# A change to a kernel

A Trainium2 kernel in raw Bass. Each change is traced through the code before it is run; then its result is given, and at the end why.

## The inputs

The reference program's inputs, by name, type and shape:

~~~text
L0_attn_x: float32 [4, 2048, 512]
L0_attn_wq: float32 [512, 512]
L0_attn_wk: float32 [512, 512]
L0_attn_wv: float32 [512, 512]
L0_attn_wo: float32 [512, 512]
L0_ffn_W_r: float32 [512, 512]
L0_ffn_W_k: float32 [512, 512]
L0_ffn_W_v: float32 [512, 512]
L0_ffn_mu_r: float32 [512]
L0_ffn_mu_k: float32 [512]
~~~

## The kernel

This version passes the check below. Parts that the changes do not touch are left out, as marked.

~~~python
from contextlib import ExitStack
import numpy as np
import concourse.bass as bass
from concourse import mybir
F32 = mybir.dt.float32
F32R = mybir.dt.float32r
ALU = mybir.AluOpType
ACT = mybir.ActivationFunctionType
AX_X = mybir.AxisListType.X
P = 128
C = 512
KB = C // P
H = 16
D = C // H
HG = P // D
G = H // HG
UNROLL = 4
T = 512
J = T // P
LN_EPS = 1e-5
DEN_EPS = 1e-6
class BlockNorm:
    def __init__(self, ctx, nc, sem):
        def sb(name, shape):
            return ctx.enter_context(nc.sbuf_tensor(name, shape, F32))
        self.nc = nc
        self.eye = sb("eye_sb", [P, P])
        self.power, self.epsilon, self.three_halves = sb("power", [P, J]), sb("epsilon", [P, J]), sb("three_halves", [P, J])
        self.x1 = [sb(f"x1_sb{i}", [P, J, C]) for i in range(2)]
        self.stats, self.mean_var = sb("f_stats", [P, J, 6]), sb("f_mean_var", [P, J, 2])
        self.rstd, self.xn = sb("f_rstd", [P, 4, J]), sb("f_xn", [P, J, C])
        self.x1_loaded = [sem(f"x1_loaded{i}") for i in range(2)]
        self.stats_done, self.meanvar_ready = sem("f_stats_done"), sem("f_meanvar_ready")
        self.rstd_step, self.rstd_ready, self.xn_ready = sem("f_rstd_step"), sem("f_rstd_ready"), sem("f_xn_ready")
    def statistics(self, dve, slot, loads):
        dve.wait_ge(self.x1_loaded[slot], loads)
        for j in range(J):
            last = self.nc.vector.bn_stats(self.stats[:, j, :], self.x1[slot][:, j, :])
        last.then_inc(self.stats_done, 1)
    def mean_and_variance(self):
        for j in range(J):
            last = self.nc.vector.bn_aggr(self.mean_var[:, j, :], self.stats[:, j, :])
        last.then_inc(self.meanvar_ready, 1)
    def normalize(self, dve, slot, count):
        dve.wait_ge(self.rstd_ready, count)
        for j in range(J):
            last = self.nc.vector.tensor_scalar(self.xn[:, j, :], self.x1[slot][:, j, :], self.mean_var[:, j, 0:1],
                                                self.rstd[:, 3, j:j + 1], ALU.subtract, ALU.mult)
        last.then_inc(self.xn_ready, 1)
    def inverse_deviation(self, pool, count):
        pool.wait_ge(self.meanvar_ready, count)
        inverse_square_root(self.nc, pool, self.mean_var[:, :, 1], [self.rstd[:, i, :] for i in range(4)],
                            self.power[:], self.epsilon[:], self.three_halves[:], self.rstd_step, self.rstd_ready, count)
def inverse_square_root(nc, pool, variance, columns, power, epsilon, three_halves, step, done, count):
    var, y, t, result = columns
    nc.gpsimd.tensor_tensor(var, variance, epsilon, ALU.add).then_inc(step, 1)
    pool.wait_ge(step, 6 * count - 5)
    nc.gpsimd.tensor_tensor(y, var, power, ALU.pow).then_inc(step, 1)
    pool.wait_ge(step, 6 * count - 4)
    nc.gpsimd.tensor_tensor(t, y, y, ALU.mult).then_inc(step, 1)
    pool.wait_ge(step, 6 * count - 3)
    nc.gpsimd.tensor_tensor(t, t, var, ALU.mult).then_inc(step, 1)
    pool.wait_ge(step, 6 * count - 2)
    nc.gpsimd.tensor_tensor(t, t, power, ALU.mult).then_inc(step, 1)
    pool.wait_ge(step, 6 * count - 1)
    nc.gpsimd.tensor_tensor(t, t, three_halves, ALU.add).then_inc(step, 1)
    pool.wait_ge(step, 6 * count)
    nc.gpsimd.tensor_tensor(result, t, y, ALU.mult).then_inc(done, 1)
def attention_phase(nc, sem, norm, x, wq, wk, wv, wo, tables, mask, tri, eye, x1_dram, ffn_raw, ffn_w):
    B, L, _ = x.shape
    tiles = B * L // P
# ... lines 72 to 77 left out
    with ExitStack() as ctx:
        def sb(name, shape, dt=F32):
            return ctx.enter_context(nc.sbuf_tensor(name, shape, dt))
        def bank(name):
            return ctx.enter_context(nc.psum_tensor(name, [P, 512], F32))
# ... lines 83 to 85 left out
        WK, WQ, WV, WO = range(4)
# ... lines 87 to 90 left out
        zeros_r = sb("zeros_r", [P, C], F32R)
        x_sb = [sb(f"x_sb{u}", [P, C]) for u in range(UNROLL)]
        stats = [sb(f"stats{u}", [P, 6]) for u in range(2)]
        mean_var = [sb(f"mean_var{u}", [P, 2]) for u in range(2)]
        rstd = [sb(f"rstd{u}", [P, 4]) for u in range(2)]
        xn = sb("xn", [P, C])
        xnT_hi = [sb(f"xnT_hi{u}", [P, KB, P], F32R) for u in range(2)]
        xnT_lo = [sb(f"xnT_lo{u}", [P, KB, P], F32R) for u in range(2)]
        k_cos, k_sin, k_sum = sb("k_cos", [P, C]), sb("k_sin", [P, C]), sb("k_sum", [P, C])
        q_cos, q_sin, q_sum = sb("q_cos", [P, C]), sb("q_sin", [P, C]), sb("q_sum", [P, C])
        k_nat = [sb(f"k_nat{u}", [P, C]) for u in range(2)]
        k_hi, k_lo = sb("k_hi", [P, C], F32R), sb("k_lo", [P, C], F32R)
        q_nat, q_norm, v_nat = sb("q_nat", [P, C]), sb("q_norm", [P, C]), sb("v_nat", [P, C])
        prod = sb("prod", [P, C])
        den = sb("den", [P, 3, H])
        kT_hi, kT_lo = sb("kT_hi", [P, G, P], F32R), sb("kT_lo", [P, G, P], F32R)
        qT = sb("qT", [P, G, P])
        qx_hi, qx_lo = sb("qx_hi", [P, G, HG, P], F32R), sb("qx_lo", [P, G, HG, P], F32R)
        probs = sb("probs", [P, G, HG * P])
        state = sb("state", [P, G, P])
        oT_hi, oT_lo = sb("oT_hi", [P, G, P], F32R), sb("oT_lo", [P, G, P], F32R)
        bank0, bank1, bank2, bank3 = bank("bank0"), bank("bank1"), bank("bank2"), bank("bank3")
        bank4, bank5, kcum, kv = bank("bank4"), bank("bank5"), bank("kcum"), bank("kv")
        xnT_ps, outT_ps = bank0, bank0
        attn_ps = bank1
        kT_ps, qT_ps = bank2, bank5
        k_ps, v_ps, q_ps = bank3, bank3, bank4
        score_ps = [bank0, bank1, bank2, bank5]
        consts_loaded, table_loaded, ffn_loaded = sem("consts_loaded"), sem("table_loaded"), sem("ffn_loaded")
        w_loaded = [sem(f"w_loaded{i}") for i in range(4)]
        w_hi_ready, w_lo_ready = sem("w_hi_ready"), sem("w_lo_ready")
        tri_ready, consts_set, zeros_set = sem("tri_ready"), sem("consts_set"), sem("zeros_set")
        x_loaded = [sem(f"x_loaded{u}") for u in range(UNROLL)]
        x1_stored = [sem(f"x1_stored{u}") for u in range(UNROLL)]
        stats_done, meanvar_ready, rstd_ready = sem("stats_done"), sem("meanvar_ready"), sem("rstd_ready")
        rstd_step = sem("rstd_step")
        xn_ready = sem("xn_ready")
        xnT_in_psum, xnT_hi_ready, xnT_ready = sem("xnT_in_psum"), sem("xnT_hi_ready"), sem("xnT_ready")
        k_in_psum, q_in_psum, v_in_psum = sem("k_in_psum"), sem("q_in_psum"), sem("v_in_psum")
        k_rotated, q_rotated = sem("k_rotated"), sem("q_rotated")
        k_summed, q_summed = sem("k_summed"), sem("q_summed")
        k_ready, k_hi_ready, k_split, k_split_used = sem("k_ready"), sem("k_hi_ready"), sem("k_split"), sem("k_split_used")
        q_ready, v_ready = sem("q_ready"), sem("v_ready")
        kcum_ready, kcum_used = sem("kcum_ready"), sem("kcum_used")
        den_summed, den_guarded, den_inverted, q_normed = sem("den_summed"), sem("den_guarded"), sem("den_inverted"), sem("q_normed")
        kT_in_psum, kT_hi_ready, kT_ready = sem("kT_in_psum"), sem("kT_hi_ready"), sem("kT_ready")
        qT_in_psum, qx_ready = sem("qT_in_psum"), sem("qx_ready")
        qx_hi_ready = [sem(f"qx_hi_ready{q}") for q in range(HG)]
        kv_ready, state_ready = sem("kv_ready"), sem("state_ready")
        scores_ready = [sem(f"scores_ready{g}") for g in range(G)]
        scores_free = [sem(f"scores_free{g}") for g in range(G)]
        outT_in_psum, oT_hi_ready, oT_ready = sem("outT_in_psum"), sem("oT_hi_ready"), sem("oT_ready")
        attn_ready, x1_ready = sem("attn_ready"), sem("x1_ready")
        block = ctx.enter_context(nc.Block())
        def heads(ap):
            return ap.rearrange("p (h d) -> p h d", d=D)
        raw = [ffn_raw[0][:, :, :], ffn_raw[1][:, :, :], ffn_raw[2][:, :, :], probs[:, :, :]]
        def split3(psum, lhs_hi, lhs_lo, rhs_hi, rhs_lo, start, stop):
            nc.tensor.matmul(psum, lhs_hi, rhs_hi, start=start, stop=False)
            nc.tensor.matmul(psum, lhs_lo, rhs_hi, start=False, stop=False)
            return nc.tensor.matmul(psum, lhs_hi, rhs_lo, start=False, stop=stop)
        @block.sync
        def _(sp):
            for u in range(2):
                sp.dma_start(x_sb[u][:], x_tiles[u, :, :]).then_inc(x_loaded[u], 16)
            sp.dma_start(raw[WK], w_dram[WK].rearrange("(k p) n -> p k n", p=P)).then_inc(w_loaded[WK], 16)
            for dst, src in ((eye_sb, eye), (tri_sb, tri), (mask_sb, mask)):
# ... lines 158 to 168 left out
            def store(tile, turn, u):
                sp.wait_ge(x1_ready, tile + 2)
                sp.dma_start(x1_tiles[bass.ds(tile, 1), :, :].rearrange("o p c -> (o p) c"),
                             x_sb[u][:]).then_inc(x1_stored[u], 16)
                sp.wait_ge(x1_stored[u], 16 * turn + 16)
            def turns(first, last):
                with sp.Fori(first, last) as turn:
                    for u in range(UNROLL):
                        tile = turn * UNROLL + u
                        store(tile, turn, u)
                        sp.dma_start(x_sb[u][:], x_tiles[bass.ds(tile + UNROLL, 1), :, :].rearrange("o p c -> (o p) c")).then_inc(x_loaded[u], 16)
            turns(0, inner)
            for i in range(2):
                sp.dma_start(norm.x1[i][:, :, :], x1_blocks[i, :, :, :]).then_inc(norm.x1_loaded[i], 16)
            turns(inner, tiles // UNROLL - 1)
            for u in range(UNROLL):
                store(tiles - UNROLL + u, tiles // UNROLL - 1, u)
                if u < 2:
                    sp.dma_start(x_sb[u][:], x_tiles[u, :, :]).then_inc(x_loaded[u], 16)
            for u in range(2):
                sp.wait_ge(x_loaded[u], 16 * (tiles // UNROLL) + 16)
            sp.wait_ge(ffn_loaded, 48)
        @block.tensor
        def _(pe):
            def transpose_xn():
                for k in range(KB):
                    last = nc.tensor.transpose(xnT_ps[:, k * P:(k + 1) * P], xn[:, k * P:(k + 1) * P], eye_sb[:])
                last.then_inc(xnT_in_psum, 1)
            def project(psum, slot, w, blocks=range(KB)):
                for k in blocks:
                    last = split3(psum[:], xnT_hi[slot][:, k, :], xnT_lo[slot][:, k, :],
                                  w_hi[w][:, k, :], w_lo[w][:, k, :], k == 0, k == KB - 1)
                return last
            def step(tile, u):
                ahead, here = (u + 1) % 2, u % 2
                pe.wait_ge(k_ready, tile + 1)
                pe.wait_ge(scores_free[2], tile + 1)
                for g in range(G):
                    last = nc.tensor.transpose(kT_ps[:, g * P:(g + 1) * P], k_nat[here][:, g * P:(g + 1) * P], eye_sb[:])
                last.then_inc(kT_in_psum, 1)
                pe.wait_ge(k_split, tile + 1)
                nc.tensor.matmul(kcum[:], tri_r[:, 0:P], k_hi[:], start=False, stop=False, skip_group_check=True)
                nc.tensor.matmul(kcum[:], tri_r[:, 0:P], k_lo[:], start=False, stop=True,
                                 skip_group_check=True).then_inc(kcum_ready, 1)
                pe.wait_ge(xnT_ready, tile + 2)
                pe.wait_ge(v_ready, tile + 1)
                project(k_ps, ahead, WK).then_inc(k_in_psum, 1)
                pe.wait_ge(kcum_used, tile + 1)
                nc.tensor.matmul(kcum[:], tri_r[:, P:2 * P], k_hi[:], start=False, stop=False, skip_group_check=True)
                nc.tensor.matmul(kcum[:], tri_r[:, P:2 * P], k_lo[:], start=False, stop=True,
                                 skip_group_check=True).then_inc(k_split_used, 1)
                pe.wait_ge(q_normed, tile + 1)
                pe.wait_ge(scores_free[3], tile + 1)
                for g in range(G):
                    last = nc.tensor.transpose(qT_ps[:, g * P:(g + 1) * P], q_norm[:, g * P:(g + 1) * P], eye_sb[:])
                last.then_inc(qT_in_psum, 1)
                pe.wait_ge(q_rotated, tile + 1)
                project(q_ps, ahead, WQ).then_inc(q_in_psum, 1)
                pe.wait_ge(k_rotated, tile + 2)
                project(v_ps, ahead, WV, range(KB // 2))
                pe.wait_ge(state_ready, tile + 1)
                for g in range(G):
                    for h in range(HG):
                        f = g * P + h * D
                        last = nc.tensor.matmul(kv[h * D:(h + 1) * D, g * D:(g + 1) * D], k_nat[here][:, f:f + D],
                                                v_nat[:, f:f + D], start=False, stop=True, skip_group_check=True)
                last.then_inc(kv_ready, 1)
                pe.wait_ge(kT_ready, tile + 1)
                pe.wait_ge(qx_ready, tile + 1)
                pe.wait_ge(x1_ready, tile + 1)
                for g in range(G):
                    split3(score_ps[g][:], kT_hi[:, g, :], kT_lo[:, g, :],
                           qx_hi[:, g, :, :].rearrange("p a b -> p (a b)"),
                           qx_lo[:, g, :, :].rearrange("p a b -> p (a b)"), True, True).then_inc(scores_ready[g], 1)
                pe.wait_ge(scores_free[0], tile + 2)
                for g in range(G):
                    nc.tensor.matmul(outT_ps[:, g * P:(g + 1) * P], state[:, g, :], qT[:, g, :],
                                     start=(g == 0), stop=False, skip_group_check=True)
                for g in range(G):
                    pe.wait_ge(scores_free[g], tile + 2)
                    for h in range(HG):
                        f = g * P + h * D
                        last = nc.tensor.matmul(outT_ps[h * D:(h + 1) * D, g * P:(g + 1) * P], v_nat[:, f:f + D],
                                                probs[:, g, h * P:(h + 1) * P], start=False,
                                                stop=(g == G - 1 and h == HG - 1), skip_group_check=True)
                last.then_inc(outT_in_psum, 1)
                project(v_ps, ahead, WV, range(KB // 2, KB)).then_inc(v_in_psum, 1)
                pe.wait_ge(xn_ready, tile + 3)
                pe.wait_ge(oT_ready, tile + 2)
# ... lines 258 to 278 left out
            with pe.Fori(0, B) as b:
                nc.tensor.matmul(kcum[:], zeros_r[:, 0:P], zeros_r[:], start=True, stop=True, skip_group_check=True)
                nc.tensor.matmul(kv[:], zeros_r[:, 0:P], zeros_r[:], start=True, stop=True,
                                 skip_group_check=True).then_inc(kv_ready, 1)
                with pe.Fori(0, inner) as turn:
                    for u in range(UNROLL):
                        step(b * per_batch + turn * UNROLL + u, u)
        @block.scalar
        def _(act):
            def xnT_high(slot, count):
                act.wait_ge(xnT_in_psum, count)
                nc.scalar.copy(xnT_hi[slot][:, :, :].rearrange("p k n -> p (k n)"), xnT_ps[:]).then_inc(xnT_hi_ready, 1)
            def keys(slot, count):
                act.wait_ge(k_summed, count)
                nc.scalar.activation(k_nat[slot][:], k_sum[:], ACT.Relu).then_inc(k_ready, 1)
                act.wait_ge(k_ready, count)
                nc.scalar.copy(k_hi[:], k_nat[slot][:]).then_inc(k_hi_ready, 1)
            def queries(count):
                act.wait_ge(q_summed, count)
                nc.scalar.activation(q_nat[:], q_sum[:], ACT.Relu).then_inc(q_ready, 1)
            def values(count):
                act.wait_ge(v_in_psum, count)
                nc.scalar.copy(v_nat[:], v_ps[:]).then_inc(v_ready, 1)
            def step(b, tile, u):
                act.wait_ge(kT_in_psum, tile + 1)
                nc.scalar.copy(kT_hi[:, :, :].rearrange("p g n -> p (g n)"), kT_ps[:]).then_inc(kT_hi_ready, 1)
                act.wait_ge(kv_ready, tile + b + 1)
                for q in range(HG):
                    own = slice(q * D, (q + 1) * D)
                    last = nc.scalar.copy(state[own, :, own], kv[own, 0:G * D].rearrange("p (g n) -> p g n", g=G))
                last.then_inc(state_ready, 1)
                act.wait_ge(qT_in_psum, tile + 1)
                nc.scalar.copy(qT[:, :, :].rearrange("p g n -> p (g n)"), qT_ps[:])
                for q in range(HG):
                    own = slice(q * D, (q + 1) * D)
                    nc.scalar.copy(qx_hi[own, :, q, :], qT_ps[own, :].rearrange("p (g n) -> p g n", g=G)).then_inc(qx_hi_ready[q], 1)
                act.wait_ge(k_split_used, tile + 1)
                keys((u + 1) % 2, tile + 2)
                act.wait_ge(q_normed, tile + 1)
                queries(tile + 2)
                act.wait_ge(outT_in_psum, tile + 1)
                nc.scalar.copy(oT_hi[:, :, :].rearrange("p g n -> p (g n)"), outT_ps[:]).then_inc(oT_hi_ready, 1)
                values(tile + 2)
                xnT_high(u % 2, tile + 3)
            for i in (WK, WQ, WV, WO):
                act.wait_ge(w_loaded[i], 16)
                nc.scalar.copy(w_hi[i][:, :, :], raw[i]).then_inc(w_hi_ready, 1)
                if i == WK:
                    xnT_high(0, 1)
            act.wait_ge(consts_loaded, 48)
            nc.scalar.copy(tri_r[:], tri_sb[:]).then_inc(tri_ready, 1)
            keys(0, 1)
            queries(1)
            values(1)
            xnT_high(1, 2)
            act.wait_ge(consts_set, 1)
            act.wait_ge(zeros_set, 1)
            with act.Fori(0, B) as b:
                with act.Fori(0, inner) as turn:
# ... lines 338 to 340 left out
        def _(dve):
            def normalize_stats(slot, loads):
                dve.wait_ge(x_loaded[slot], loads)
                nc.vector.bn_stats(stats[slot % 2][:], x_sb[slot][:]).then_inc(stats_done, 1)
            def mean_and_variance(slot):
                nc.vector.bn_aggr(mean_var[slot % 2][:], stats[slot % 2][:]).then_inc(meanvar_ready, 1)
            def normalize(slot, count):
                dve.wait_ge(rstd_ready, count)
                nc.vector.tensor_scalar(xn[:], x_sb[slot][:], mean_var[slot % 2][:, 0:1], rstd[slot % 2][:, 3:4],
                                        ALU.subtract, ALU.mult).then_inc(xn_ready, 1)
            def xnT_low(slot, count):
                dve.wait_ge(xnT_hi_ready, count)
                nc.vector.tensor_tensor(xnT_lo[slot][:, :, :].rearrange("p k n -> p (k n)"), xnT_ps[:],
                                        xnT_hi[slot][:, :, :].rearrange("p k n -> p (k n)").bitcast(F32),
                                        ALU.subtract).then_inc(xnT_ready, 1)
            def rotate(psum, by_cos, by_sin, position, done):
                pair = table_sb[:, bass.ds(position, 1), :] if not isinstance(position, int) else table_sb[:, position:position + 1, :]
                cos = pair[:, :, 0:D].broadcast_to([P, H, D])
                sin = pair[:, :, D:2 * D].rearrange("p o (f c) -> p o f c", c=2).broadcast_to([P, H, D // 2, 2])
                nc.vector.tensor_tensor(heads(by_cos[:]), heads(psum[:]), cos, ALU.mult)
                swapped = psum[:].rearrange("p (h f c) -> p h f c", h=H, c=2)[:, :, :, ::-1]
                nc.vector.tensor_tensor(by_sin[:].rearrange("p (h f c) -> p h f c", h=H, c=2), swapped, sin,
                                        ALU.mult).then_inc(done, 1)
            def step(turn, tile, all_turn, u):
                dve.wait_ge(q_ready, tile + 1)
                dve.wait_ge(kcum_ready, tile + 1)
                nc.vector.tensor_tensor(prod[:], q_nat[:], kcum[:], ALU.mult).then_inc(kcum_used, 1)
                dve.wait_ge(kcum_used, tile + 1)
                nc.vector.tensor_reduce(den[:, 0, :], heads(prod[:]), AX_X, ALU.add).then_inc(den_summed, 1)
                dve.wait_ge(den_summed, tile + 1)
                nc.vector.tensor_scalar_add(den[:, 1, :], den[:, 0, :], DEN_EPS).then_inc(den_guarded, 1)
                dve.wait_ge(den_guarded, tile + 1)
                nc.vector.reciprocal(den[:, 2, :], den[:, 1, :]).then_inc(den_inverted, 1)
                dve.wait_ge(den_inverted, tile + 1)
                nc.vector.tensor_tensor(heads(q_norm[:]), heads(q_nat[:]),
                                        den[:, 2, :].rearrange("p (h o) -> p h o", o=1).broadcast_to([P, H, D]),
                                        ALU.mult).then_inc(q_normed, 1)
                dve.wait_ge(kT_hi_ready, tile + 1)
                nc.vector.tensor_tensor(kT_lo[:, :, :].rearrange("p g n -> p (g n)"), kT_ps[:],
                                        kT_hi[:, :, :].rearrange("p g n -> p (g n)").bitcast(F32),
                                        ALU.subtract).then_inc(kT_ready, 1)
                dve.wait_ge(k_in_psum, tile + 2)
                dve.wait_ge(k_summed, tile + 1)
                rotate(k_ps, k_cos, k_sin, turn * UNROLL + u + 1, k_rotated)
                ahead = (u + 2) % UNROLL
                normalize_stats(ahead, 16 * all_turn + (16 if u < 2 else 32))
                dve.wait_ge(stats_done, tile + 3)
                for q in range(HG):
                    own = slice(q * D, (q + 1) * D)
                    dve.wait_ge(qx_hi_ready[q], tile + 1)
                    last = nc.vector.tensor_tensor(qx_lo[own, :, q, :], qT_ps[own, :].rearrange("p (g n) -> p g n", g=G),
                                                   qx_hi[own, :, q, :].bitcast(F32), ALU.subtract)
                last.then_inc(qx_ready, 1)
                mean_and_variance(ahead)
                dve.wait_ge(q_in_psum, tile + 2)
                dve.wait_ge(q_summed, tile + 1)
                rotate(q_ps, q_cos, q_sin, turn * UNROLL + u + 1, q_rotated)
                for g in range(G):
                    dve.wait_ge(scores_ready[g], tile + 1)
                    nc.vector.tensor_tensor(probs[:, g, :].rearrange("p (h n) -> p h n", h=HG),
                                            score_ps[g][:].rearrange("p (h n) -> p h n", h=HG),
                                            mask_sb[:].rearrange("p (o n) -> p o n", o=1).broadcast_to([P, HG, P]),
                                            ALU.mult).then_inc(scores_free[g], 1)
                normalize(ahead, tile + 3)
                dve.wait_ge(oT_hi_ready, tile + 1)
                nc.vector.tensor_tensor(oT_lo[:, :, :].rearrange("p g n -> p (g n)"), outT_ps[:],
                                        oT_hi[:, :, :].rearrange("p g n -> p (g n)").bitcast(F32),
                                        ALU.subtract).then_inc(oT_ready, 1)
                xnT_low(u % 2, tile + 3)
                dve.wait_ge(attn_ready, tile + 1)
                nc.vector.tensor_tensor(x_sb[u][:], x_sb[u][:], attn_ps[:], ALU.add).then_inc(x1_ready, 1)
            nc.vector.memset(norm.power[:], -0.5)
            nc.vector.memset(norm.epsilon[:], LN_EPS)
            nc.vector.memset(norm.three_halves[:], 1.5)
            nc.vector.memset(state[:, :, :], 0.0)
            nc.vector.memset(zeros_r[:].bitcast(F32), 0.0).then_inc(consts_set, 1)
            for u in range(2):
                normalize_stats(u, 16)
                dve.wait_ge(stats_done, u + 1)
                mean_and_variance(u)
            normalize(0, 1)
            for free in (oT_ready, x1_ready, *scores_free):
                dve.sem_inc(free, 1)
            for i in (WK, WQ, WV, WO):
                dve.wait_ge(w_hi_ready, i + 1)
                nc.vector.tensor_tensor(w_lo[i][:, :, :], raw[i], w_hi[i][:, :, :].bitcast(F32),
                                        ALU.subtract).then_inc(w_lo_ready, 1)
                if i == WK:
                    xnT_low(0, 1)
                    normalize(1, 2)
                if i == WQ:
                    dve.wait_ge(table_loaded, 16)
                    dve.wait_ge(k_in_psum, 1)
                    rotate(k_ps, k_cos, k_sin, 0, k_rotated)
            dve.wait_ge(q_in_psum, 1)
            rotate(q_ps, q_cos, q_sin, 0, q_rotated)
            xnT_low(1, 2)
            dve.wait_ge(zeros_set, 1)
            def batch(b):
                with dve.Fori(0, inner) as turn:
                    for u in range(UNROLL):
                        step(turn, b * per_batch + turn * UNROLL + u, b * inner + turn + 0, u)
            with dve.Fori(0, B - 1) as b:
                batch(b)
            norm.statistics(dve, 0, 16)
            dve.wait_ge(norm.stats_done, 1)
            norm.mean_and_variance()
            batch(B - 1)
            norm.normalize(dve, 0, 1)
        @block.gpsimd
        def _(pool):
            def inverse_deviation(slot, count):
                pool.wait_ge(meanvar_ready, count)
                inverse_square_root(nc, pool, mean_var[slot][:, 1:2], [rstd[slot][:, i:i + 1] for i in range(4)],
                                    norm.power[:, 0:1], norm.epsilon[:, 0:1], norm.three_halves[:, 0:1],
                                    rstd_step, rstd_ready, count)
            def keys(count):
                pool.wait_ge(k_rotated, count)
                nc.gpsimd.tensor_tensor(k_sum[:], k_cos[:], k_sin[:], ALU.add).then_inc(k_summed, 1)
            def queries(count):
                pool.wait_ge(q_rotated, count)
                nc.gpsimd.tensor_tensor(q_sum[:], q_cos[:], q_sin[:], ALU.add).then_inc(q_summed, 1)
            def keys_low(slot, count):
                pool.wait_ge(k_hi_ready, count)
                nc.gpsimd.tensor_tensor(k_lo[:], k_nat[slot][:], k_hi[:].bitcast(F32), ALU.subtract).then_inc(k_split, 1)
            def step(tile, u):
                pool.wait_ge(k_ready, tile + 1)
                keys(tile + 2)
                inverse_deviation(u % 2, tile + 3)
                pool.wait_ge(q_ready, tile + 1)
                queries(tile + 2)
                keys_low((u + 1) % 2, tile + 2)
            pool.wait_ge(consts_set, 1)
            inverse_deviation(0, 1)
            inverse_deviation(1, 2)
            nc.gpsimd.memset(qx_hi[:, :, :, :].bitcast(F32), 0.0)
            nc.gpsimd.memset(qx_lo[:, :, :, :].bitcast(F32), 0.0).then_inc(zeros_set, 1)
            keys(1)
            queries(1)
            keys_low(0, 1)
            def batch(b):
                with pool.Fori(0, inner) as turn:
                    for u in range(UNROLL):
                        step(b * per_batch + turn * UNROLL + u, u)
            with pool.Fori(0, B - 1) as b:
                batch(b)
            norm.inverse_deviation(pool, 1)
            batch(B - 1)
def mix_phase(nc, sem, norm, x1_dram, w_raw, mu, out, blocks_per_batch):
    N = blocks_per_batch
    blocks = x1_dram.shape[0] // T
    B = blocks // N
    x1_blocks = x1_dram.rearrange("(n j p) c -> n p j c", p=P, j=J)
    out_tiles = out.rearrange("b (n p) c -> (b n) p c", p=P)
    x1_sb, x1_loaded, xn, xn_ready = norm.x1, norm.x1_loaded, norm.xn, norm.xn_ready
    with ExitStack() as ctx:
        def sb(name, shape, dt=F32):
            return ctx.enter_context(nc.sbuf_tensor(name, shape, dt))
        WR, WK, WV = range(3)
# ... lines 500 to 514 left out
        xT_ps = [ctx.enter_context(nc.psum_tensor(f"xT_ps{i}", [P, 512], F32)) for i in range(2)]
        k_ps = [ctx.enter_context(nc.psum_tensor(f"f_k_ps{i}", [P, 512], F32)) for i in range(2)]
        xT_ps += k_ps
        r_ps = [ctx.enter_context(nc.psum_tensor(f"f_r_ps{i}", [P, 512], F32)) for i in range(2)]
        v_ps = [ctx.enter_context(nc.psum_tensor(f"f_v_ps{i}", [P, 512], F32)) for i in range(2)]
# ... lines 520 to 522 left out
        def sems(name):
            return [sem(f"{name}{i}") for i in range(4)]
# ... lines 525 to 530 left out
        block = ctx.enter_context(nc.Block())
        def split3(psum, lhs_hi, lhs_lo, rhs_hi, rhs_lo, start, stop):
            nc.tensor.matmul(psum, lhs_hi, rhs_hi, start=start, stop=False)
            nc.tensor.matmul(psum, lhs_lo, rhs_hi, start=False, stop=False)
            return nc.tensor.matmul(psum, lhs_hi, rhs_lo, start=False, stop=stop)
# ... lines 536 to 538 left out
            def store(n, j):
                sp.wait_ge(result_ready[j], n + 1 + (j >= 2))
                sp.dma_start(out_tiles[bass.ds(n * J + j, 1), :, :].rearrange("o p c -> (o p) c"), result[j % 2][:]).then_inc(stored[j], 16)
# ... lines 542 to 557 left out
            def transposes(n):
                pe.wait_ge(xn_ready, n + 1)
                for k in range(KB):
                    if k >= 2:
                        pe.wait_ge(relu_done[k], n + 1)
                    for j in range(J):
                        last = nc.tensor.transpose(xT_ps[k][:, j * P:(j + 1) * P], xn[:, j, k * P:(k + 1) * P], norm.eye[:])
                    last.then_inc(xT_in_psum[k], 1)
            def step(n):
                for m in range(KB):
                    pe.wait_ge(relu_done[(m + 2) % 4], n + 1)
                    for k in range(KB):
                        if m == 0:
                            pe.wait_ge(m_ready[1][k], n + 1)
                        last = split3(k_ps[m % 2][:], w_hi[WK][:, k, m * P:(m + 1) * P], w_lo[WK][:, k, m * P:(m + 1) * P],
                                      m_hi[1][:, k, :], m_lo[1][:, k, :], k == 0, k == KB - 1)
                    last.then_inc(k_in_psum[m], 1)
                for j in range(J):
                    tok = slice(j * P, (j + 1) * P)
                    pe.wait_ge(gate_ready[(j + 2) % 4], n + 1)
                    if j == 0:
                        pe.wait_ge(w_lo_ready, 3)
                    for k in range(KB):
                        if j == 0:
                            pe.wait_ge(m_ready[0][k], n + 1)
                        last = split3(r_ps[j % 2][:], m_hi[0][:, k, tok], m_lo[0][:, k, tok],
                                      w_hi[WR][:, k, :], w_lo[WR][:, k, :], k == 0, k == KB - 1)
                    last.then_inc(r_in_psum[j], 1)
                transposes(n + 1)
                for j in range(J):
                    tok = slice(j * P, (j + 1) * P)
                    pe.wait_ge(gated_ready[(j + 2) % 4], n + 1 + (j >= 2))
                    for k in range(KB):
                        if j == 0:
                            pe.wait_ge(ka_ready[k], n + 1 + (k >= 2))
                        last = split3(v_ps[j % 2][:], ka_hi[:, k, tok], ka_lo[:, k, tok],
                                      w_hi[WV][:, k, :], w_lo[WV][:, k, :], k == 0, k == KB - 1)
                    last.then_inc(v_in_psum[j], 1)
# ... lines 596 to 603 left out
        @block.scalar
        def _(act):
            def part_of_previous(m, k, count):
                act.wait_ge(xT_ready[k], count)
                nc.scalar.activation(part[m][k % 2][:], xT[:, k, 0:T], ACT.Copy,
                                     scale=rest_sb[:, m, k:k + 1]).then_inc(part_ready[m], 1)
            def mixed_high(m, k, count):
                act.wait_ge(mixed_ready[m], count * KB - (KB - 1 - k))
                nc.scalar.copy(m_hi[m][:, k, :], mixed[m][k % 2][:]).then_inc(m_hi_ready[m], 1)
            def gather_xT(count):
                for k in range(KB):
                    act.wait_ge(xT_in_psum[k], count)
                    act.wait_ge(carried, count)
                    nc.scalar.copy(xT[:, k, 1:T + 1], xT_ps[k][:]).then_inc(xT_ready[k], 1)
            def mix_keys(count):
                part_of_previous(1, 0, count)
                for k in range(KB):
                    if k + 1 < KB:
                        part_of_previous(1, k + 1, count)
                    mixed_high(1, k, count)
            def step(n):
                part_of_previous(0, 0, n + 1)
                for k in range(KB):
                    if k + 1 < KB:
                        part_of_previous(0, k + 1, n + 1)
                    mixed_high(0, k, n + 1)
                    act.wait_ge(k_in_psum[k], n + 1)
                    nc.scalar.activation(k_relu[k % 2][:], k_ps[k % 2][:], ACT.Relu).then_inc(relu_done[k], 1)
                    if k >= 1:
                        act.wait_ge(square_done[k - 1], n + 1)
                        nc.scalar.copy(ka_hi[:, k - 1, :], k_square[(k - 1) % 2][:]).then_inc(ka_hi_ready[k - 1], 1)
                act.wait_ge(square_done[KB - 1], n + 1)
                nc.scalar.copy(ka_hi[:, KB - 1, :], k_square[(KB - 1) % 2][:]).then_inc(ka_hi_ready[KB - 1], 1)
                for j in range(J):
                    act.wait_ge(r_in_psum[j], n + 1)
                    act.wait_ge(gated_ready[j], n + 1)
                    nc.scalar.activation(gate[:, j, :], r_ps[j % 2][:], ACT.Sigmoid).then_inc(gate_ready[j], 1)
                gather_xT(n + 2)
                mix_keys(n + 2)
            def weights_high(w):
                nc.scalar.copy(w_hi[w][:, :, :], w_raw[w][:, :, :]).then_inc(w_hi_ready, 1)
            weights_high(WK)
            gather_xT(1)
            act.wait_ge(rest_ready, 1)
            mix_keys(1)
            weights_high(WR)
# ... lines 650 to 654 left out
        def _(dve):
            def mix(m, k, count):
                dve.wait_ge(part_ready[m], count * KB - (KB - 1 - k))
                if k >= 2:
                    dve.wait_ge(m_ready[m][k - 2], count)
                nc.vector.scalar_tensor_tensor(mixed[m][k % 2][:], xT[:, k, 1:T + 1], mu_sb[:, m, k:k + 1],
                                               part[m][k % 2][:], ALU.mult, ALU.add).then_inc(mixed_ready[m], 1)
            def mixed_low(m, k, count):
                dve.wait_ge(m_hi_ready[m], count * KB - (KB - 1 - k))
                nc.vector.tensor_tensor(m_lo[m][:, k, :], mixed[m][k % 2][:], m_hi[m][:, k, :].bitcast(F32),
                                        ALU.subtract).then_inc(m_ready[m][k], 1)
            def activation_low(k, count):
                dve.wait_ge(ka_hi_ready[k], count)
                nc.vector.tensor_tensor(ka_lo[:, k, :], k_square[k % 2][:], ka_hi[:, k, :].bitcast(F32),
                                        ALU.subtract).then_inc(ka_ready[k], 1)
            def apply_gate(j, n):
                dve.wait_ge(v_in_psum[j], n + 1)
                dve.wait_ge(gate_ready[j], n + 1 + (j >= 2))
                dve.wait_ge(result_ready[(j + 2) % 4], n + 1)
                nc.vector.tensor_tensor(gated[j % 2][:], v_ps[j % 2][:], gate[:, j, :], ALU.mult).then_inc(gated_ready[j], 1)
            def step(n, i, loads):
                mix(0, 0, n + 1)
                for k in range(KB):
                    if k + 1 < KB:
                        mix(0, k + 1, n + 1)
                    mixed_low(0, k, n + 1)
                    if 1 <= k < KB - 1:
                        activation_low(k - 1, n + 1)
                slot = (i + 1) % 2
                norm.statistics(dve, slot, loads)
                activation_low(KB - 2, n + 1)
                dve.wait_ge(norm.stats_done, n + 2)
                if i + 1 < N:
                    nc.vector.tensor_copy(xT[:, :, 0:1], xT[:, :, T:T + 1]).then_inc(carried, 1)
                else:
                    nc.vector.memset(xT[:, :, 0:1], 0.0).then_inc(carried, 1)
                norm.mean_and_variance()
                activation_low(KB - 1, n + 1)
                norm.normalize(dve, slot, n + 2)
                mix(1, 0, n + 2)
                mix(1, 1, n + 2)
                mixed_low(1, 0, n + 2)
                apply_gate(0, n)
                mix(1, 2, n + 2)
                mixed_low(1, 1, n + 2)
                apply_gate(1, n)
                mix(1, 3, n + 2)
                mixed_low(1, 2, n + 2)
                mixed_low(1, 3, n + 2)
                apply_gate(2, n)
                apply_gate(3, n)
# ... lines 706 to 710 left out
            def weights_low(w, count):
                dve.wait_ge(w_hi_ready, count)
                nc.vector.tensor_tensor(w_lo[w][:, :, :], w_raw[w][:, :, :], w_hi[w][:, :, :].bitcast(F32),
                                        ALU.subtract).then_inc(w_lo_ready, 1)
            weights_low(WK, 1)
            mix(1, 0, 1)
# ... lines 717 to 726 left out
        def _(pool):
            def step(n, i):
                for m in range(KB):
                    pool.wait_ge(relu_done[m], n + 1 + (m >= 2))
                    pool.wait_ge(ka_ready[(m + 2) % 4], n + 1)
                    nc.gpsimd.tensor_tensor(k_square[m % 2][:], k_relu[m % 2][:], k_relu[m % 2][:], ALU.mult).then_inc(square_done[m], 1)
                norm.inverse_deviation(pool, n + 2)
                for j in range(J):
                    pool.wait_ge(gated_ready[j], n + 2)
                    pool.wait_ge(stored[(j + 2) % 4], n * 16 + 16)
                    nc.gpsimd.tensor_tensor(result[j % 2][:], gated[j % 2][:], x1_sb[i % 2][:, j, :], ALU.add).then_inc(result_ready[j], 1)
            for i in (2, 3):
                pool.sem_inc(ka_ready[i], 1)
# ... lines 740 to 744 left out
def layer(nc, x, wq, wk, wv, wo, w_r, w_k, w_v, mu, tables, mask, tri, eye, out):
    B, L, _ = x.shape
    x1_dram = nc.dram_tensor("x1_dram", [B * L, C], F32, kind="Internal").ap()
    with ExitStack() as ctx:
        def sem(name):
            return ctx.enter_context(nc.semaphore(name))
        ffn_raw = [ctx.enter_context(nc.sbuf_tensor(f"ffn_raw{i}", [P, KB, C], F32)) for i in range(3)]
        norm = BlockNorm(ctx, nc, sem)
        attention_phase(nc, sem, norm, x, wq, wk, wv, wo, tables, mask, tri, eye, x1_dram, ffn_raw, [w_r, w_k, w_v])
        mix_phase(nc, sem, norm, x1_dram, ffn_raw, mu, out, L // 512)
# ... lines 755 to 759 left out
    row = np.concatenate([np.repeat(cos, 2, axis=1), np.stack([-sin, sin], axis=-1).reshape(length, D)], axis=1)
    table = row.reshape(length // P, P, 2 * D).transpose(1, 0, 2)
    table = np.ascontiguousarray(np.concatenate([table, table[:, :1]], axis=1))
    at = np.arange(P)
    upto = (at[:, None] <= at[None, :]).astype(np.float32)
    after = np.float32(1.0) - upto
    return {"tables": table, "mask": upto, "tri": np.concatenate([upto, after], axis=1),
            "eye": np.eye(P, dtype=np.float32)}
def kernel(L0_attn_x, L0_attn_wq, L0_attn_wk, L0_attn_wv, L0_attn_wo, L0_ffn_W_r, L0_ffn_W_k, L0_ffn_W_v,
# ... lines 769 to 781 left out
    ins = {name: nc.dram_tensor(f"in_{name}", a.shape, F32, kind="ExternalInput").ap() for name, a in arrays.items()}
    out = nc.dram_tensor("out", x.shape, F32, kind="ExternalOutput").ap()
# ... lines 784 to 787 left out
~~~

## The check

Each version is built for the chip and then run in the instruction-level simulator with its race detector on. The run must end, and the outputs must be finite and agree with the reference within bounds. A version can fail by a data race, a semaphore race, a deadlock, NaN or inf, wrong values, a read of memory that it has not written, or a refusal by the build. The simulator fills memory that was never written with NaN and refuses most reads of bytes that still belong to an earlier tile.

## Change 1, to the kernel above

~~~diff
--- before.py
+++ after.py
@@ -103,9 +103,10 @@
         q_nat, q_norm, v_nat = sb("q_nat", [P, C]), sb("q_norm", [P, C]), sb("v_nat", [P, C])
         prod = sb("prod", [P, C])
         den = sb("den", [P, 3, H])
-        kT_hi, kT_lo = sb("kT_hi", [P, G, P], F32R), sb("kT_lo", [P, G, P], F32R)
+        kT_pair = [sb(f"kT_pair{i}", [P, G, P], F32R) for i in range(2)]
         qT = sb("qT", [P, G, P])
-        qx_hi, qx_lo = sb("qx_hi", [P, G, HG, P], F32R), sb("qx_lo", [P, G, HG, P], F32R)
+        qx_hi = [sb(f"qx_hi{i}", [P, G, 2, P], F32R) for i in range(2)]
+        qx_lo = sb("qx_lo", [P, G, 2, P], F32R)
         probs = sb("probs", [P, G, HG * P])
         state = sb("state", [P, G, P])
         oT_hi, oT_lo = sb("oT_hi", [P, G, P], F32R), sb("oT_lo", [P, G, P], F32R)
@@ -133,8 +134,9 @@
         q_ready, v_ready = sem("q_ready"), sem("v_ready")
         kcum_ready, kcum_used = sem("kcum_ready"), sem("kcum_used")
         den_summed, den_guarded, den_inverted, q_normed = sem("den_summed"), sem("den_guarded"), sem("den_inverted"), sem("q_normed")
-        kT_in_psum, kT_hi_ready, kT_ready = sem("kT_in_psum"), sem("kT_hi_ready"), sem("kT_ready")
-        qT_in_psum, qx_ready = sem("qT_in_psum"), sem("qx_ready")
+        kT_in_psum, kT_ready = sem("kT_in_psum"), sem("kT_ready")
+        kT_hi_ready = [sem(f"kT_hi_ready{i}") for i in range(2)]
+        qT_in_psum, qx_ready, qx_doubled, qT_ready = sem("qT_in_psum"), sem("qx_ready"), sem("qx_doubled"), sem("qT_ready")
         qx_hi_ready = [sem(f"qx_hi_ready{q}") for q in range(HG)]
         kv_ready, state_ready = sem("kv_ready"), sem("state_ready")
         scores_ready = [sem(f"scores_ready{g}") for g in range(G)]
@@ -142,6 +144,7 @@
         outT_in_psum, oT_hi_ready, oT_ready = sem("outT_in_psum"), sem("oT_hi_ready"), sem("oT_ready")
         attn_ready, x1_ready = sem("attn_ready"), sem("x1_ready")
         block = ctx.enter_context(nc.Block())
+        half = [slice(0, P // 2), slice(P // 2, P)]
         def heads(ap):
             return ap.rearrange("p (h d) -> p h d", d=D)
         raw = [ffn_raw[0][:, :, :], ffn_raw[1][:, :, :], ffn_raw[2][:, :, :], probs[:, :, :]]
@@ -183,9 +186,9 @@
             turns(inner, tiles // UNROLL - 1)
             for u in range(UNROLL):
                 store(tiles - UNROLL + u, tiles // UNROLL - 1, u)
-                if u < 2:
+                if u < 3:
                     sp.dma_start(x_sb[u][:], x_tiles[u, :, :]).then_inc(x_loaded[u], 16)
-            for u in range(2):
+            for u in range(3):
                 sp.wait_ge(x_loaded[u], 16 * (tiles // UNROLL) + 16)
             sp.wait_ge(ffn_loaded, 48)
         @block.tensor
@@ -235,11 +238,19 @@
                 last.then_inc(kv_ready, 1)
                 pe.wait_ge(kT_ready, tile + 1)
                 pe.wait_ge(qx_ready, tile + 1)
+                pe.wait_ge(qx_doubled, tile + 1)
                 pe.wait_ge(x1_ready, tile + 1)
                 for g in range(G):
-                    split3(score_ps[g][:], kT_hi[:, g, :], kT_lo[:, g, :],
-                           qx_hi[:, g, :, :].rearrange("p a b -> p (a b)"),
-                           qx_lo[:, g, :, :].rearrange("p a b -> p (a b)"), True, True).then_inc(scores_ready[g], 1)
+                    if g == G - 1:
+                        pe.wait_ge(qT_ready, tile + 1)
+                    for i in range(2):
+                        pair_ps = score_ps[g][:, i * 2 * P:(i + 1) * 2 * P]
+                        nc.tensor.matmul(pair_ps, kT_pair[i][:, g, :], qx_hi[i][:, g, :, :].rearrange("p a b -> p (a b)"),
+                                         start=True, stop=False, skip_group_check=True)
+                        last = nc.tensor.matmul(pair_ps, kT_pair[i][half[i], g, :],
+                                                qx_lo[half[i], g, :, :].rearrange("p a b -> p (a b)"),
+                                                start=False, stop=True, skip_group_check=True)
+                    last.then_inc(scores_ready[g], 1)
                 pe.wait_ge(scores_free[0], tile + 2)
                 for g in range(G):
                     nc.tensor.matmul(outT_ps[:, g * P:(g + 1) * P], state[:, g, :], qT[:, g, :],
@@ -301,17 +312,26 @@
                 nc.scalar.copy(v_nat[:], v_ps[:]).then_inc(v_ready, 1)
             def step(b, tile, u):
                 act.wait_ge(kT_in_psum, tile + 1)
-                nc.scalar.copy(kT_hi[:, :, :].rearrange("p g n -> p (g n)"), kT_ps[:]).then_inc(kT_hi_ready, 1)
+                for i in range(2):
+                    nc.scalar.copy(kT_pair[i][half[i], :, :].rearrange("p g n -> p (g n)"),
+                                   kT_ps[half[i], :]).then_inc(kT_hi_ready[i], 1)
                 act.wait_ge(kv_ready, tile + b + 1)
                 for q in range(HG):
                     own = slice(q * D, (q + 1) * D)
                     last = nc.scalar.copy(state[own, :, own], kv[own, 0:G * D].rearrange("p (g n) -> p g n", g=G))
                 last.then_inc(state_ready, 1)
                 act.wait_ge(qT_in_psum, tile + 1)
-                nc.scalar.copy(qT[:, :, :].rearrange("p g n -> p (g n)"), qT_ps[:])
                 for q in range(HG):
                     own = slice(q * D, (q + 1) * D)
-                    nc.scalar.copy(qx_hi[own, :, q, :], qT_ps[own, :].rearrange("p (g n) -> p g n", g=G)).then_inc(qx_hi_ready[q], 1)
+                    nc.scalar.copy(qx_hi[q // 2][own, :, q % 2, :],
+                                   qT_ps[own, :].rearrange("p (g n) -> p g n", g=G)).then_inc(qx_hi_ready[q], 1)
+                for q in range(HG):
+                    own, other = slice(q * D, (q + 1) * D), slice((q + 2) % 4 * D, ((q + 2) % 4 + 1) * D)
+                    act.wait_ge(qx_hi_ready[q], tile + 1)
+                    last = nc.scalar.copy(qx_hi[q // 2][other, :, q % 2, :], qx_hi[q // 2][own, :, q % 2, :])
+                last.then_inc(qx_doubled, 1)
+                act.wait_ge(qx_ready, tile + 1)
+                nc.scalar.copy(qT[:, :, :].rearrange("p g n -> p (g n)"), qT_ps[:]).then_inc(qT_ready, 1)
                 act.wait_ge(k_split_used, tile + 1)
                 keys((u + 1) % 2, tile + 2)
                 act.wait_ge(q_normed, tile + 1)
@@ -375,23 +395,21 @@
                 nc.vector.tensor_tensor(heads(q_norm[:]), heads(q_nat[:]),
                                         den[:, 2, :].rearrange("p (h o) -> p h o", o=1).broadcast_to([P, H, D]),
                                         ALU.mult).then_inc(q_normed, 1)
-                dve.wait_ge(kT_hi_ready, tile + 1)
-                nc.vector.tensor_tensor(kT_lo[:, :, :].rearrange("p g n -> p (g n)"), kT_ps[:],
-                                        kT_hi[:, :, :].rearrange("p g n -> p (g n)").bitcast(F32),
-                                        ALU.subtract).then_inc(kT_ready, 1)
+                for i in range(2):
+                    dve.wait_ge(kT_hi_ready[i], tile + 1)
+                    last = nc.vector.tensor_tensor(kT_pair[i][half[1 - i], :, :].rearrange("p g n -> p (g n)"), kT_ps[half[i], :],
+                                                   kT_pair[i][half[i], :, :].rearrange("p g n -> p (g n)").bitcast(F32),
+                                                   ALU.subtract)
+                last.then_inc(kT_ready, 1)
                 dve.wait_ge(k_in_psum, tile + 2)
                 dve.wait_ge(k_summed, tile + 1)
                 rotate(k_ps, k_cos, k_sin, turn * UNROLL + u + 1, k_rotated)
-                ahead = (u + 2) % UNROLL
-                normalize_stats(ahead, 16 * all_turn + (16 if u < 2 else 32))
-                dve.wait_ge(stats_done, tile + 3)
                 for q in range(HG):
                     own = slice(q * D, (q + 1) * D)
                     dve.wait_ge(qx_hi_ready[q], tile + 1)
-                    last = nc.vector.tensor_tensor(qx_lo[own, :, q, :], qT_ps[own, :].rearrange("p (g n) -> p g n", g=G),
-                                                   qx_hi[own, :, q, :].bitcast(F32), ALU.subtract)
+                    last = nc.vector.tensor_tensor(qx_lo[own, :, q % 2, :], qT_ps[own, :].rearrange("p (g n) -> p g n", g=G),
+                                                   qx_hi[q // 2][own, :, q % 2, :].bitcast(F32), ALU.subtract)
                 last.then_inc(qx_ready, 1)
-                mean_and_variance(ahead)
                 dve.wait_ge(q_in_psum, tile + 2)
                 dve.wait_ge(q_summed, tile + 1)
                 rotate(q_ps, q_cos, q_sin, turn * UNROLL + u + 1, q_rotated)
@@ -401,14 +419,17 @@
                                             score_ps[g][:].rearrange("p (h n) -> p h n", h=HG),
                                             mask_sb[:].rearrange("p (o n) -> p o n", o=1).broadcast_to([P, HG, P]),
                                             ALU.mult).then_inc(scores_free[g], 1)
-                normalize(ahead, tile + 3)
+                normalize((u + 2) % UNROLL, tile + 3)
                 dve.wait_ge(oT_hi_ready, tile + 1)
                 nc.vector.tensor_tensor(oT_lo[:, :, :].rearrange("p g n -> p (g n)"), outT_ps[:],
                                         oT_hi[:, :, :].rearrange("p g n -> p (g n)").bitcast(F32),
                                         ALU.subtract).then_inc(oT_ready, 1)
                 xnT_low(u % 2, tile + 3)
+                normalize_stats((u + 3) % UNROLL, 16 * all_turn + (16 if u == 0 else 32))
+                dve.wait_ge(stats_done, tile + 4)
                 dve.wait_ge(attn_ready, tile + 1)
                 nc.vector.tensor_tensor(x_sb[u][:], x_sb[u][:], attn_ps[:], ALU.add).then_inc(x1_ready, 1)
+                mean_and_variance((u + 3) % UNROLL)
             nc.vector.memset(norm.power[:], -0.5)
             nc.vector.memset(norm.epsilon[:], LN_EPS)
             nc.vector.memset(norm.three_halves[:], 1.5)
@@ -435,6 +456,9 @@
             dve.wait_ge(q_in_psum, 1)
             rotate(q_ps, q_cos, q_sin, 0, q_rotated)
             xnT_low(1, 2)
+            normalize_stats(2, 16)
+            dve.wait_ge(stats_done, 3)
+            mean_and_variance(2)
             dve.wait_ge(zeros_set, 1)
             def batch(b):
                 with dve.Fori(0, inner) as turn:
@@ -464,20 +488,22 @@
                 pool.wait_ge(k_hi_ready, count)
                 nc.gpsimd.tensor_tensor(k_lo[:], k_nat[slot][:], k_hi[:].bitcast(F32), ALU.subtract).then_inc(k_split, 1)
             def step(tile, u):
+                inverse_deviation((u + 1) % 2, tile + 4)
                 pool.wait_ge(k_ready, tile + 1)
                 keys(tile + 2)
-                inverse_deviation(u % 2, tile + 3)
                 pool.wait_ge(q_ready, tile + 1)
                 queries(tile + 2)
                 keys_low((u + 1) % 2, tile + 2)
             pool.wait_ge(consts_set, 1)
             inverse_deviation(0, 1)
             inverse_deviation(1, 2)
-            nc.gpsimd.memset(qx_hi[:, :, :, :].bitcast(F32), 0.0)
+            for i in range(2):
+                nc.gpsimd.memset(qx_hi[i][:, :, :, :].bitcast(F32), 0.0)
             nc.gpsimd.memset(qx_lo[:, :, :, :].bitcast(F32), 0.0).then_inc(zeros_set, 1)
             keys(1)
             queries(1)
             keys_low(0, 1)
+            inverse_deviation(0, 3)
             def batch(b):
                 with pool.Fori(0, inner) as turn:
                     for u in range(UNROLL):
~~~

### Trace

1. The diff, in order.
 - `kT_hi`/`kT_lo` become `kT_pair[0..1]`; `qx_hi` becomes two `[P, G, 2, P]` tensors; `qx_lo` shrinks to `[P, G, 2, P]`.
 - Semaphores: `kT_hi_ready` becomes a list of two; `qx_doubled` and `qT_ready` are new. `half` is two slices of 64 partitions.
 - SP tail: slots 0..2 are reloaded and awaited instead of 0..1.
 - PE scores: two groups of 256 columns per bank, each one K=128 and one K=64 matmul; new waits on `qx_doubled` and `qT_ready`.
 - ACT step: kT high by halves, qx_hi written and doubled, the `qT` copy moved behind `qx_ready`.
 - DVE step: kT low into the other half; statistics run one tile further ahead and move to the end of the step; `mean_and_variance` becomes the step's last instruction.
 - DVE prologue: statistics and mean for slot 2.
 - Pool: `inverse_deviation((u + 1) % 2, tile + 4)` is now first in the step; the prologue adds `inverse_deviation(0, 3)`; memsets follow the new tensors.

2. Score arithmetic. `kT_pair[0]` holds kT high of partitions 0-63 in half 0 and kT low of the same partitions in half 1. `qx_hi[0]` holds q heads 0 and 1 in partitions 0-31 and 32-63, doubled to 64-95 and 96-127 through `(q + 2) % 4`. The K=128 product is high*high plus low*high; the K=64 product adds high*low. For i=1, heads 2 and 3 lie in 64-127 and are doubled to 0-63. Cells outside the diagonal are zero from the memsets. The three terms of `split3` are all present.

3. Does the second `start=True` in a bank destroy the first group? The Trainium skill's PSUM page says that such a matmul clears only written bits over the bank, not data. Group i=0 has both its matmuls before group i=1 starts, and nothing later accumulates on columns 0-255. The data stays.

4. Row tiles: rows 0-63 and rows 64-127 both write one bank. Between them in issue order stands the K=128 matmul of i=1, which uses all rows. The two 64-row matmuls are never neighbours in one bank, so the simultaneous access of two row tiles has no printed opening.

5. Operand legality. The DVE subtract has one PSUM input and one SBUF input, both starting at partition 64i, and its output starts at 64(1-i), a quadrant start. The doubling copies move 32 partitions between quadrant starts, within SBUF. Nothing printed makes these illegal, and the F32R outputs come from the same kinds of instruction as before.

6. Bank sharing on kT_ps. DVE may read partitions 0-63 after `kT_hi_ready[0]` while ACT reads 64-127. Those are different quadrants of bank2, which the PSUM page allows. On bank5, DVE reads quadrant q after `qx_hi_ready[q]`; the full-width `qT` copy comes after `act.wait_ge(qx_ready, tile + 1)`, so it does not meet the DVE reads. Scores g=3 overwrite bank5 only after `pe.wait_ge(qT_ready, tile + 1)`; that wait also covers the `qT` reads in the outT matmuls.

7. Does ACT waiting for `qx_ready` close a cycle? In tile 0 DVE reaches the qx_lo subtracts after `k_in_psum` 2, `k_summed` 1 and the `qx_hi_ready` waits. PE gives `k_in_psum` 2 after `xnT_ready` 2 and `v_ready` 1, both from the prologue. ACT's qx_hi copies precede its wait. No cycle here.

8. Now the moved statistics; count `meanvar_ready`. DVE prologue: `for u in range(2)` gives 1 and 2, the new `mean_and_variance(2)` gives 3. Step 0 gives 4, by its last line `mean_and_variance((u + 3) % UNROLL)`. Pool prologue consumes 1, 2 and 3, so `rstd_ready` reaches 3, which satisfies `normalize((u + 2) % UNROLL, tile + 3)` in step 0. The prologue reuse of `rstd[0]` is safe: Pool's wait for 3 lies after DVE's `normalize(0, 1)`. The new `mean_var[0]` write also comes after DVE's `rstd_ready` 1 wait.

9. Where does Pool wait for the fourth? Pool step 0 opens with `inverse_deviation(1, 4)`, whose first line is `pool.wait_ge(meanvar_ready, 4)`. Only after it come `pool.wait_ge(k_ready, 1)` and `keys(2)`, which increments `k_summed` to 2. The Pool prologue ran `keys(1)` once, so `k_summed` stands at 1.

10. Can DVE step 0 reach its last line with `k_summed` at 1?
 - `q_ready` 1, `kcum_ready` 1 and the den chain are met.
 - `kT_hi_ready`, `k_in_psum` 2, `k_summed` 1, the `qx_hi_ready` waits: met.
 - `q_in_psum` 2 follows from `q_rotated` 1 and `q_summed` is 1, so the q rotation runs.
 - Scores: PE needs `k_rotated` 2, `state_ready` 1, `kT_ready` 1, `qx_ready` 1, `qx_doubled` 1, `x1_ready` 1 (pre-incremented) and `qT_ready` 1. All are met; `scores_free` reaches 2.
 - `normalize` needs `rstd_ready` 3: met.
 - Then `dve.wait_ge(oT_hi_ready, 1)`.

11. Who increments `oT_hi_ready`? ACT, in its step, after `outT_in_psum`. ACT step 0 in order: kT high, state, qx_hi, doubling, `qT`, `act.wait_ge(k_split_used, 1)`, then `keys(1, 2)`, which begins `act.wait_ge(k_summed, 2)`. The `oT_hi` copy stands behind that wait in one in-order stream. The DVE prologue pre-increments only `oT_ready`, `x1_ready` and `scores_free`, not `oT_hi_ready`.

12. The ring for tile 0: Pool holds at `meanvar_ready` >= 4 with value 3. DVE holds at `oT_hi_ready` >= 1 with value 0, ahead of `mean_and_variance(3)`. ACT holds at `k_summed` >= 2 with value 1. Pool's `keys(2)` is behind its own wait. Could another increment break it? The `norm` object has its own `meanvar_ready`, a separate semaphore. Omitted PE lines 258-278 could not remove the printed waits of the three queues; omitted ACT and DVE lines 338-340 are the end of the loop and the opening of the DVE block. `k_summed` is incremented only in Pool's `keys`. In the old step Pool ran `keys(tile + 2)` first and waited for a mean that DVE had produced mid-step, before `oT_hi_ready`, so the ring was open there.

13. Remaining places. The `x_loaded` threshold for slot (u+3)%4: u=0 uses slot 3 of the same turn, 16 per turn plus 16; u=1..3 use slots 0..2 of the next turn, plus 32. These match the loads, and the last turn uses the third reload in the tail. Slot 2's initial load lies in omitted SP lines 158-168.

14. Weighing. The arithmetic, PSUM groups and new handshakes hold on the printed lines. The Pool reordering gives a three-engine ring in the very first tile on every schedule: Pool to DVE to ACT to Pool. Nothing before it reads unwritten bytes or leaves accesses unordered. The forecast is a deadlock in tile 0.

Verdict before the run: it deadlocks (chance of passing: 3 in 100).

### Result

The version failed with a data race.

~~~text
PsumBankConflict: PSUM bank conflict (core 0): PE WRITE(bank0) and the earlier PE WRITE(bank0) both use PSUM bank 0, partitions 0-31, and nothing orders them: the earlier instruction is PE instruction #106 and engine PE is only synchronized with PE instructions through #70. PSUM collision: two Tensor Engine matmuls from different row tiles (stationary operands at SBUF partitions 0 and 64, tiling mode 64x128) write the same PSUM bank quadrant (partitions 0-127 and 0-127) without ordering. The PE array runs different row tiles of one tiling mode concurrently; on trn2 this is NRT error 1004 (PSUM_COLLISION) at 4 or more fp32 columns per matmul and silently wrong sums at 1-2 columns.
Prior Instruction I-392 :  PE Matmult out=[dt.float32@bank0_set:[[512, 128], [1, 256]]] in=[dt.float32r@qx_lo_set:[[1024, 64], [1, 256]], dt.float32r@kT_pair0_set:[[512, 64], [1, 128]]] start_tensor_calc=False stop_tensor_calc=True tile_size=(64, 128) tile_position=(0, 0) 
Current Instruction I-394 :  PE Matmult out=[dt.float32@bank0_set+256:[[512, 128], [1, 256]]] in=[dt.float32r@qx_lo_set+65536:[[1024, 64], [1, 256]], dt.float32r@kT_pair1_set+32768:[[512, 64], [1, 128]]] start_tensor_calc=False stop_tensor_calc=True tile_size=(64, 128) tile_position=(64, 0)  update:S[scores_ready0]++1
~~~

## Trying a fix

The message names two writes of `bank0`, both K=64 matmuls of g=0: I-392 reads `kT_pair[0]` at row tile (0, 0), I-394 reads `kT_pair[1]` at (64, 0). The new slice `half[i]` makes them different row tiles of mode 64x128, writing all four quadrants. I-392 increments nothing and PE never waits between them, so PE is synchronized only through #70, short of #106. The intervening K=128 matmul, trusted in step 4, is no synchronization. Their disjoint columns do not matter. Every g repeats this. A repair is a completion increment on the first K=64 matmul and a PE wait before the second, which keeps the pairing. The ring of steps 9 to 12 is a second fault: Pool's inverse deviation must follow `keys_low`, since its mean comes at DVE's step end.

~~~diff
--- before.py
+++ after.py
@@ -144,4 +144,5 @@
         outT_in_psum, oT_hi_ready, oT_ready = sem("outT_in_psum"), sem("oT_hi_ready"), sem("oT_ready")
         attn_ready, x1_ready = sem("attn_ready"), sem("x1_ready")
+        first_pair_done = sem("first_pair_done")
         block = ctx.enter_context(nc.Block())
         half = [slice(0, P // 2), slice(P // 2, P)]
@@ -248,7 +249,11 @@
                         nc.tensor.matmul(pair_ps, kT_pair[i][:, g, :], qx_hi[i][:, g, :, :].rearrange("p a b -> p (a b)"),
                                          start=True, stop=False, skip_group_check=True)
+                        if i == 1:
+                            pe.wait_ge(first_pair_done, tile * G + g + 1)
                         last = nc.tensor.matmul(pair_ps, kT_pair[i][half[i], g, :],
                                                 qx_lo[half[i], g, :, :].rearrange("p a b -> p (a b)"),
                                                 start=False, stop=True, skip_group_check=True)
+                        if i == 0:
+                            last.then_inc(first_pair_done, 1)
                     last.then_inc(scores_ready[g], 1)
                 pe.wait_ge(scores_free[0], tile + 2)
@@ -489,5 +494,4 @@
                 nc.gpsimd.tensor_tensor(k_lo[:], k_nat[slot][:], k_hi[:].bitcast(F32), ALU.subtract).then_inc(k_split, 1)
             def step(tile, u):
-                inverse_deviation((u + 1) % 2, tile + 4)
                 pool.wait_ge(k_ready, tile + 1)
                 keys(tile + 2)
@@ -495,4 +499,5 @@
                 queries(tile + 2)
                 keys_low((u + 1) % 2, tile + 2)
+                inverse_deviation((u + 1) % 2, tile + 4)
             pool.wait_ge(consts_set, 1)
             inverse_deviation(0, 1)
~~~

Each tile adds `G` increments, so `tile * G + g + 1` counts exactly the first K=64 matmul of this bank, already issued; the wait orders the pair and cannot block forever. Pool now delivers both sums and `k_lo` before waiting for the mean, and DVE needs that deviation only in the next step. The remaining risks are one more semaphore and an unseen fault in the doubling, the 64-partition operands or the left-out initial load of slot 2. A pass is likely. Chance of passing: 83 in 100.

The patched version passed the check.

The pass confirms both hunks only together; neither was run alone, so the Pool move is not proven by a run, and the patched version was not run on a chip. The wait cures the race and gives up PE's run through each pair; Pool's deviation loses its first place. "must follow `keys_low`" is false: of Pool's increments in the same step, `oT_hi` needs only those of `k_summed` and `q_summed`, so on the printed lines following `queries` is enough, and Pool could wait for the mean there. The PE lines that lead to `attn_ready`, which DVE also needs before its mean, are left out.

## Why change 1 failed

The deciding rule is in the message and in the Trainium skill's PSUM page: different row tiles may not write one bank at once. The earlier kernel used full-row `split3` here, so no pair of row tiles arose.

Error 1004 is measured for such tiles that overlap. The run was in the simulator, so it does not show whether these two overlap on a chip with a full-row matmul between them.

The trace in hindsight. Step 4 went wrong. It saw both row tiles in one bank, and from "never neighbours in one bank", which is true of the issue order, it concluded that simultaneous access "has no printed opening". That conclusion does not hold for the check: it assumed that an intervening K=128 matmul orders them, and the detector does not count it as ordering them; no wait does so either. The printed slices `half[i]` and the shared `score_ps[g]` showed the pair. Step 14's claim that nothing earlier leaves accesses unordered falls with it, and so does its forecast of a deadlock as the first failure.

The ring of steps 9-12 holds on the printed lines. No run reached it, because the g=0 score matmuls precede it: PE must finish the scores before DVE can reach its `oT_hi_ready` wait. The patched version opens it: Pool does `keys(tile + 2)` and `queries(tile + 2)` before it waits for `meanvar_ready` at `tile + 4`, so ACT can reach `oT_hi` and DVE the end of its step.

To carry over. When a matmul is cut to fewer contraction rows, list the start partitions of all partial-row matmuls that write each PSUM bank; two different row tiles of one tiling mode in one bank and quadrant need a real ordering, and a full-row matmul issued between them should not be counted as one.
